# A change to a kernel

A Trainium2 kernel in raw Bass. Each change is traced through the code before it is run; then its result is given, and at the end why.

## The inputs

The reference program's inputs, by name, type and shape:

~~~text
x: float32 [4, 512, 128]
ctx_1024: float32 [4, 154, 128]
mask_BxS2_ff1: float32 [4, 154]
mask_Bx1xSxS2_ff0: float32 [4, 1, 512, 154]
L0_xattn_wq: float32 [128, 128]
L0_xattn_wk: float32 [128, 128]
L0_xattn_wv: float32 [128, 128]
L0_xattn_wo: float32 [128, 128]
L0_xattn_bo: float32 [128]
L0_xattn_ln_gamma: float32 [128]
L0_xattn_ln_beta: float32 [128]
L1_xattn_sa_wq: float32 [128, 128]
L1_xattn_sa_bq: float32 [128]
L1_xattn_sa_wk: float32 [128, 128]
L1_xattn_sa_bk: float32 [128]
L1_xattn_sa_wv: float32 [128, 128]
L1_xattn_sa_bv: float32 [128]
L1_xattn_sa_wo: float32 [128, 128]
L1_xattn_sa_bo: float32 [128]
L1_xattn_ca_wq: float32 [128, 128]
L1_xattn_ca_bq: float32 [128]
L1_xattn_ca_wk: float32 [128, 128]
L1_xattn_ca_bk: float32 [128]
L1_xattn_ca_wv: float32 [128, 128]
L1_xattn_ca_bv: float32 [128]
L1_xattn_ca_wo: float32 [128, 128]
L1_xattn_ca_bo: float32 [128]
L1_xattn_ln1_g: float32 [128]
L1_xattn_ln1_b: float32 [128]
L1_xattn_ln2_g: float32 [128]
L1_xattn_ln2_b: float32 [128]
L1_xattn_ln3_g: float32 [128]
L1_xattn_ln3_b: float32 [128]
L1_xattn_router_w: float32 [128, 8]
L1_xattn_router_b: float32 [8]
L1_xattn_e_w1: float32 [8, 128, 512]
L1_xattn_e_b1: float32 [8, 512]
L1_xattn_e_w2: float32 [8, 512, 128]
L1_xattn_e_b2: float32 [8, 128]
L2_xattn_ln1_g: float32 [128]
L2_xattn_ln1_b: float32 [128]
L2_xattn_ln2_g: float32 [128]
L2_xattn_ln2_b: float32 [128]
L2_xattn_ln3_g: float32 [128]
L2_xattn_ln3_b: float32 [128]
L2_xattn_a1_wq: float32 [128, 128]
L2_xattn_a1_wk: float32 [128, 128]
L2_xattn_a1_wv: float32 [128, 128]
L2_xattn_a1_wo: float32 [128, 128]
L2_xattn_a1_bo: float32 [128]
L2_xattn_a2_wq: float32 [128, 128]
L2_xattn_a2_wk: float32 [128, 128]
L2_xattn_a2_wv: float32 [128, 128]
L2_xattn_a2_wo: float32 [128, 128]
L2_xattn_a2_bo: float32 [128]
L2_xattn_ff_w1: float32 [128, 1024]
L2_xattn_ff_b1: float32 [1024]
L2_xattn_ff_w2: float32 [512, 128]
L2_xattn_ff_b2: float32 [128]
L2_xattn_d_q1: float32 [1]
L2_xattn_d_k1: float32 [1]
L2_xattn_d_v1: float32 [1]
L2_xattn_d_w1: float32 [1]
L2_xattn_d_q2: float32 [1]
L2_xattn_d_k2: float32 [1]
L2_xattn_d_v2: float32 [1]
L2_xattn_d_w2: float32 [1]
L3_xattn_ln1_w: float32 [128]
L3_xattn_ln2_w: float32 [128]
L3_xattn_Wq: float32 [128, 1024]
L3_xattn_Wk: float32 [128, 256]
L3_xattn_Wv: float32 [128, 256]
L3_xattn_Wo: float32 [1024, 128]
L3_xattn_Wgate: float32 [128, 512]
L3_xattn_Wup: float32 [128, 512]
L3_xattn_Wdown: float32 [512, 128]
~~~

## The kernel

This version passes the check below. Parts that the changes do not touch are left out, as marked.

~~~python
import concourse.bass as bass
import numpy as np
from concourse import mybir
from contextlib import ExitStack
B, TOKENS, CTX, D = 4, 512, 154, 128
P = 128
HEADS, HD = 16, 8
TILES = TOKENS // P
CTX_TAIL = CTX - P
GQ_HEADS, KV_HEADS, GQ_HD = 16, 4, 64
EXPERTS, FF = 8, 512
CH = FF // P
ROUND = 1.5 * 2.0 ** 23
HALF_ROUND = 1024.0
LOWEST = -1.0e30
GROUPS = HEADS // 4
PAIRS = HEADS // 2
SLOTS = 12
CODE_SLOTS = 8
STEPS = 32
QUANT_LAG, GROUPED_LAG = 3, 2
GROUPED = 16
COLS = ["L1_xattn_sa_bq", "L1_xattn_sa_bk", "L1_xattn_ca_bq", "L1_xattn_ca_bk",
        "L0_xattn_ln_gamma", "L0_xattn_ln_beta", "L1_xattn_ln1_g", "L1_xattn_ln1_b", "L1_xattn_ln2_g",
        "L1_xattn_ln2_b", "L2_xattn_ln1_g", "L2_xattn_ln1_b", "L2_xattn_ln2_g", "L2_xattn_ln2_b",
        "L2_xattn_ln3_g", "L2_xattn_ln3_b", "L3_xattn_ln1_w", "L3_xattn_ln2_w"]
ROWS = ["L1_xattn_sa_bv", "L1_xattn_ca_bv",
# ... lines 28 to 30 left out
ATTN_WEIGHTS = [pre + w for pre in ("L0_xattn_", "L1_xattn_sa_", "L1_xattn_ca_", "L2_xattn_a1_", "L2_xattn_a2_")
                for w in ("wq", "wk", "wv", "wo")]
STEPS_SIZES = ["L2_xattn_d_q1", "L2_xattn_d_k1", "L2_xattn_d_v1", "L2_xattn_d_w1",
               "L2_xattn_d_q2", "L2_xattn_d_k2", "L2_xattn_d_v2", "L2_xattn_d_w2"]
Q_TERMS = [0, 0, 1, 0, 2, 1, 1, 2]
K_TERMS = [0, 1, 0, 2, 0, 1, 2, 1]
STACK = len(Q_TERMS) * HD
STAGES = 9
L0, SELF, CROSS, MOE, QSELF, QCROSS, FF0, GQA, FF1 = range(STAGES)
EXACT_UNITS, QUANT_UNITS = range(0, 12), range(16, 24)
def stage(u):
    return u // B
def seq(u):
    return u % B
def is_cross(u):
    return stage(u) in (L0, CROSS, QCROSS)
def is_causal(u):
    return stage(u) == SELF
def exact_steps(u):
    return [(c, n) for c in range(PAIRS) for n in range(2 if is_cross(u) else TILES)]
def exact_batches(u):
    out = []
    for g in range(GROUPS):
        if is_cross(u):
            out.append((g, [[(j, 0, 0, 0)] for j in range(4)] + [[(None, 1, 0, 0)]]))
        else:
            out.append((g, [[(j, 0, 0, 0)] for j in range(4)]))
            out.append((g, [[(j, 1, P, 0), (j, 3, 3 * P, 3 * P)] for j in range(4)]))
            out.append((g, [[(j, 2, 2 * P, 0), (j + 1, 2, 2 * P, 2 * P)] for j in (0, 2)]))
    return out
STEP_BASE, BLOCKS, BATCHES, BATCH_BASE, FIRST_SLOT = {}, [], [], {}, {}
# ... lines 62 to 70 left out
EXACT_STEPS = steps_so_far
EXACT_SLOTS = len(BLOCKS)
PER = {u: (5 if is_cross(u) else 10) for u in EXACT_UNITS}
PER_GROUP = {u: len(exact_steps(u)) // GROUPS for u in EXACT_UNITS}
def next_group(u, g):
    return (u, g + 1) if g + 1 < GROUPS else (u + 1, 0) if u + 1 in EXACT_UNITS else None
def steps_in_slot(w):
    u, g = BLOCKS[w][:2]
    n = (w - FIRST_SLOT[u]) % PER[u]
    to = next_group(u, g)
    if to is None:
        return []
    v, h = to
    a, b = (min(PER_GROUP[v], PER_GROUP[v] * m // (PER[u] - 3)) for m in (n, n + 1))
    return [(v, h * PER_GROUP[v] + i) for i in range(a, b)]
def weigh_in_slot(w):
    if w >= 2 and (w - 1 == EXACT_SLOTS or w - 1 < EXACT_SLOTS and BLOCKS[w - 2][2] != BLOCKS[w - 1][2]):
        return BLOCKS[w - 2][2]
    return None
QUANT_BASE, QUANT_STEPS = {}, []
# ... lines 91 to 94 left out
QUANT_LAST = {QUANT_BASE[u + 1] + QUANT_LAG + 1: u for u in QUANT_UNITS}
def quant_step(n):
    u, n = QUANT_STEPS[n]
    return (u, n // 4, n % 2, 2 * (n // 2 % 2), 2) if is_cross(u) else (u, n // 8, n % 2, n // 2 % 4, 1)
def at(table, slot, *items):
    table.setdefault(slot, []).extend(items)
def schedule():
    exact, moe, quant, ff0, gqa, ff1 = {}, {}, {}, {}, {}, {}
    before = [("ctx", 0), ("x", 0), ("pads", 0), ("K", 0), ("Q", 0), ("kt", 0)]
    for u in EXACT_UNITS:
        f, per, nxt = FIRST_SLOT[u], PER[u], u + 1
# ... lines 106 to 157 left out
    for u in QUANT_UNITS:
        f, per = QUANT_BASE[u], QUANT_BASE[u + 1] - QUANT_BASE[u]
        if u == 16:
            for slot, name in ((0, "M4a"), (2, "M4b"), (4, "M5a"), (6, "M5b"), (8, "H")):
                at(quant, f + slot, (name, u - 1))
        else:
            for slot, name in zip((5, 6, 8) if per == 16 else (6, 8, 10), "WMH"):
                at(quant, f + slot, (name, u - 1))
        if u + 1 in QUANT_UNITS:
            for slot, name in zip((9, 11, 12) if per == 16 else (14, 18, 22), "QKV"):
                at(quant, f + slot, (name, u + 1))
    for slot, *items in ((0, ("W", 23), ("zg", 24)), (1, ("gK", 28, 0)), (2, ("M", 23)), (3, ("gK", 28, 1)), (4, ("H", 23)),
# ... lines 170 to 172 left out
        at(ff0, slot, *items)
    def queries(v, first, places):
        for n, place in enumerate(places):
            yield place, "gqb" if n % 2 else "gqa", v, first + n // 2
# ... lines 177 to 205 left out
SCHEDULE = schedule()
BEFORE, EXACT_ITEMS, MOE_ITEMS, QUANT_ITEMS, FF0_ITEMS, GQA_ITEMS, FF1_ITEMS, AFTER = SCHEDULE
THROUGH_MISC = {"ctx": 1, "x": 1, "K": 1, "Q": 1, "V": 1, "tops": 1, "N1": 1, "N2": 1,
                "W": 1, "H": 1, "cnc": 1, "R1": 1, "C": 1, "B": 1, "gK": 1, "gV": 1, "gqa": 1, "gqb": 1, "gt": 1, "Wt": 1}
def count_items():
    misc, m = {}, 0
    for table in SCHEDULE:
        for slot in sorted(table):
            for item in table[slot]:
                misc[item] = m
                m += THROUGH_MISC.get(item[0], 0)
        if table is BEFORE:
            misc[("tops", 0, 0)] = m
            m += 1
    return misc
MISC = count_items()
def out_of(*item):
    return MISC[item] + THROUGH_MISC[item[0]]
def norm_index(u, second=False):
    return u if u < 12 else 12 + 2 * (u - 12) + second if u < 16 else u + 4
HT_SCALE = ["L0_xattn_ln_gamma", "L1_xattn_ln1_g", "L1_xattn_ln2_g", "L2_xattn_ln1_g",
            "L2_xattn_ln2_g", "L2_xattn_ln3_g", "L3_xattn_ln1_w", "L3_xattn_ln2_w"]
HT_BIAS = ["L0_xattn_ln_beta", "L1_xattn_ln1_b", "L1_xattn_ln2_b", "L2_xattn_ln1_b",
           "L2_xattn_ln2_b", "L2_xattn_ln3_b"]
POST_NORMS = ["L0_xattn_ln_gamma", "L1_xattn_ln1_g", "L1_xattn_ln2_g", "L1_xattn_ln3_g"]
POST_BIAS = ["L0_xattn_ln_beta", "L1_xattn_ln1_b", "L1_xattn_ln2_b", "L1_xattn_ln3_b"]
NEXT_BIAS = ["L1_xattn_sa_bo", "L1_xattn_ca_bo", None, "L2_xattn_a1_bo", "L2_xattn_a2_bo", "L2_xattn_ff_b2"]
def build(nc, io, out):
    fp32, bf16, fp16, u32 = mybir.dt.float32, mybir.dt.bfloat16, mybir.dt.float16, mybir.dt.uint32
    ALU, ACT, AX = mybir.AluOpType, mybir.ActivationFunctionType, mybir.AxisListType
    ctx = ExitStack()
    with ctx:
        def sb(name, shape, dt=fp32):
            return ctx.enter_context(nc.sbuf_tensor(name, shape, dt))
        def sem(name):
            return ctx.enter_context(nc.semaphore(name))
        ident = sb("ident", [P, P])
        ident_half = sb("ident_half", [P, P], fp16)
        ident_bf = sb("ident_bf", [P, P], bf16)
        causalT = sb("causalT", [P, P], bf16)
        causal = sb("causal", [P, P], bf16)
# ... lines 247 to 297 left out
        arena = sb("arena", [P, 28992])
        def place(area, at):
            def put(shape, dt=fp32):
                size = int(np.prod(shape[1:])) * (4 if dt in (fp32, u32) else 2)
                size4 = (size + 3) // 4
                flat = area[:, at[0] // 4:at[0] // 4 + size4]
                at[0] += 4 * size4
                if dt != fp32:
                    flat = flat.bitcast(dt)
                flat = flat[:, 0:int(np.prod(shape[1:]))]
                names = "abcdef"[:len(shape) - 1]
                if len(shape) == 2:
                    return flat
                sizes_of = {n: z for n, z in zip(names[1:], shape[2:])}
                return flat.rearrange("p (" + " ".join(names) + ") -> p " + " ".join(names), **sizes_of)
            return put
        put = place(late, [0])
        k_half = put([P, 2, 2, PAIRS, TOKENS], bf16)
        put = place(late, [0])
        e_w1, e_w2 = put([P, EXPERTS, FF]), put([P, EXPERTS, CH, D])
        put = place(late, [0])
# ... lines 319 to 323 left out
        put = place(arena, [0])
# ... lines 325 to 343 left out
        put = place(arena, [0])
        e_h = put([P, 2, CH, TOKENS])
        quant_at = [16384]
        put = place(arena, quant_at)
        qT_codes, k4_codes = put([P, 2, TOKENS], bf16), put([P, 2, 4, TOKENS], bf16)
        v_quant, v_quant_tail = put([P, 2, TILES, HEADS, 32], bf16), put([P, 2, HEADS, 32], bf16)
        probs, codes = put([P, 2, 2, TOKENS]), put([P, 2, 2, TOKENS], fp16)
        pT_codes = put([P, CODE_SLOTS, TILES, 2 * P], bf16)
        q_round, k_round, v_round = put([P, TOKENS]), put([P, TOKENS]), put([P, TILES, D])
        ff_at = quant_at[0]
        put = place(arena, [ff_at])
        ff_h, ff_g = put([P, 2, CH, TOKENS]), put([P, 2, TOKENS])
        put = place(arena, [0])
        gq_oT = put([P, GQ_HEADS // 2, TOKENS])
        gq_qT, gq_kT = put([P, 2, GQ_HEADS // 2, TOKENS]), put([P, 2, KV_HEADS, CTX])
        gq_v, turn, k_turn = put([P, 2, 2, KV_HEADS * GQ_HD]), put([P, 2, TOKENS]), put([P, 2, CTX])
        gq_p = put([P, 2, 4, P])
        gqa_at = [ff_at]
        put = place(arena, gqa_at)
        gq_pT, gq_pT_tail = put([P, 2, 4, TOKENS]), put([P, 2, TOKENS])
        gq_exp_p, shifted, mask_add = put([P, 3, 4, CTX]), put([P, 3, 4, CTX]), put([P, 2, TILES, CTX])
        gq_p_tail = put([P, 2, TILES, 4, 32])
        score = [ctx.enter_context(nc.psum_tensor(f"score{i}", [P, 2, 512], fp32)) for i in range(2)]
        trans = [ctx.enter_context(nc.psum_tensor(f"trans{i}", [P, 512], fp32)) for i in range(2)]
        acc = ctx.enter_context(nc.psum_tensor("acc", [P, 512], fp32))
        misc = ctx.enter_context(nc.psum_tensor("misc", [P, 512], fp32))
        misc_t = misc[:, :].rearrange("p (t d) -> p t d", t=TILES)
        up_bank = [score[0][:, 0, :], score[0][:, 1, :], score[1][:, 0, :], score[1][:, 1, :]]
        scratch = {side: nc.dram_tensor(f"{side}_terms", [2 * HD, 3, PAIRS, TOKENS], bf16)
                   for side in "qk"}
        k_terms_ctx = nc.dram_tensor("k_terms_ctx", [2 * HD, 3, PAIRS, P + 32], bf16)
# ... lines 375 to 426 left out
        quant_top = sem("quant_top")
        quant_top_scaled = sem("quant_top_scaled")
        quant_exp = sem("quant_exp")
        quant_inv = sem("quant_inv")
        codes_ready = sem("codes_ready")
        codes_raised = sem("codes_raised")
        codes_copied = sem("codes_copied")
        pair_weighed = sem("pair_weighed")
        gate_raised = sem("gate_raised")
# ... lines 436 to 446 left out
        gq_inv = sem("gq_inv")
        gq_p_ready = sem("gq_p_ready")
        gq_p_raised = sem("gq_p_raised")
# ... lines 450 to 452 left out
        def whole(t):
            return t[tuple(slice(None) for _ in t.shape)]
        def col(name):
            n = COLS.index(name)
            return cols[:, n:n + 1]
        def row_all(name):
            return rows[:, ROWS.index(name):ROWS.index(name) + 1, :].to_broadcast([P, TILES, D])
        def w_of(u, n):
            at = 4 * (stage(u) if stage(u) < MOE else stage(u) - 1) + n
            return attn_w[:, at, :]
# ... lines 463 to 466 left out
        SEQUENCE_LOADS = 9
        with nc.Block() as once:
# ... lines 469 to 477 left out
            def _(sp):
                for dst, src in loads:
                    sp.dma_start(dst, src).then_inc(weights_in, 16)
# ... lines 481 to 498 left out
            @once.gpsimd
            def _(pool):
                nc.gpsimd.memset(ctx_in, 0.0)
                nc.gpsimd.memset(pad_col, 1.0).then_inc(ctx_in_cleared, 1)
# ... lines 503 to 512 left out
                nc.gpsimd.memset(ones_tail, 0.0).then_inc(cleared, 1)
                pool.wait_ge(cleared, 3)
                wide = v_cols.rearrange("p t (a i j) c -> p (t a) i j c", i=2, j=4)
                for i in range(2):
                    nc.gpsimd.memset(wide[:, :, i, :, 16 + HD * i:16 + HD * (i + 1)], 1.0)
            @once.vector
            def _(dve):
# ... lines 520 to 528 left out
                    for i in range(2):
                        at_col = i * (P + HD) + 32 * j + 16
                        nc.vector.memset(v_tail[rows_j, :, at_col:at_col + HD], 1.0)
                nc.vector.tensor_copy(ident_half[:, :], ident[:, :])
                nc.vector.tensor_copy(ident_bf[:, :], ident[:, :])
                nc.vector.tensor_copy(causal[:, :], causal_f)
                nc.vector.tensor_copy(causalT[:, :], causalT_f)
# ... lines 536 to 546 left out
        with nc.Block() as block:
            @block.sync
            def _(sp):
                for dst, src in [(e_b2[:, :], io["L1_xattn_e_b2"]), (ff_w1[:, :], io["L2_xattn_ff_w1"]),
                                 (ff_w2[:, :, :], io["L2_xattn_ff_w2"].rearrange("(c p) d -> p c d", p=P))]:
                    sp.dma_start(dst, src).then_inc(ff_in, 16)
                for u in EXACT_UNITS:
                    width = P + 32 if is_cross(u) else TOKENS
                    keys = (k_half_ctx if is_cross(u) else k_half)[:, u % 2, :, :, :]
                    for side, terms, done, stacked in (("k", K_TERMS, k_out, k_stacked), ("q", Q_TERMS, q_out, q_stacked)):
                        wide = width if side == "k" else TOKENS
                        terms_of = (k_terms_ctx if side == "k" and is_cross(u) else scratch[side]).ap()
                        sp.wait_ge(parts_ready, 2 * u + (1 if side == "k" else 2))
                        if u:
                            sp.wait_ge(stacked, 16 * 2 * len(terms) * u)
                        for t in range(3):
                            sp.dma_start(terms_of[:, t, :, :].rearrange("r c k -> c r k"), parts[side][:, t, 0:wide])                                .then_inc(done, 16)
                        sp.wait_ge(done, 48 * (u + 1))
                        if u >= 2:
                            sp.wait_ge(scoresT_ready, FIRST_SLOT[u - 1])
                        if u == SELF * B and side == "k":
                            sp.wait_ge(k_half_cleared, 1)
                        for s in range(2):
                            for n, term in enumerate(terms):
                                r = slice(s * STACK + n * HD, s * STACK + (n + 1) * HD)
                                dst = keys[r, s, :, :] if side == "k" else q_stack[r, u % 2, :, :]
                                sp.dma_start(dst, terms_of[s * HD:(s + 1) * HD, term, :, :]).then_inc(stacked, 16)
                    if u == 9:
                        sp.dma_start(e_w1, io["L1_xattn_e_w1"].rearrange("e d f -> d e f")).then_inc(expert_in, 16)
                        sp.dma_start(e_w2, io["L1_xattn_e_w2"].rearrange("e (c p) d -> p e c d", p=P))\
                            .then_inc(expert_in, 16)
                sp.wait_ge(down_raised, EXPERTS * B)
                for dst, src in [(rope, io["rope"]), (gq_wk, io["wk"]), (gq_wk_rot, io["wk_rot"]),
                                 (gq_wv, io["L3_xattn_Wv"]), (gq_wq, io["L3_xattn_Wq"]), (gq_wq_rot, io["wq_rot"]),
                                 (gq_wo, io["L3_xattn_Wo"].rearrange("(c p) d -> p c d", p=P)),
                                 (w_gate, io["L3_xattn_Wgate"]), (w_up, io["L3_xattn_Wup"]),
                                 (w_down, io["L3_xattn_Wdown"].rearrange("(c p) d -> p c d", p=P))]:
                    sp.dma_start(dst, src).then_inc(gqa_in, 16)
                for b in range(B):
                    if b >= 2:
                        sp.wait_ge(gq_top, GROUPED * (b - 1))
                    sp.dma_start(mask_add[:, b % 2, :, :],
                                 mask_dram[slice(b, b + 1), :, :, :].rearrange("a p t k -> p (a t) k"))\
                        .then_inc(mask_in[b], 16)
                for b in range(B):
                    sp.wait_ge(ff_added, B + b + 1)
                    sp.dma_start(out_dram[slice(b, b + 1), :, :, :].rearrange("a p t d -> p (a t) d"),
                                 y[:, (FF1 * B + b) % 2, :, :]).then_inc(out_written[b], 16)
                for b in range(B):
                    sp.wait_ge(out_written[b], 16)
            @block.tensor
            def _(pe):
                def to_misc(m):
                    if m:
                        pe.wait_ge(misc_read, m)
                def raise_context(src):
                    nc.tensor.transpose(misc[:, 0:P], src[:, 0, :], ident[:, :])
                    return nc.tensor.transpose(misc[:, P:CTX], src[0:CTX_TAIL, 1, :], ident[0:CTX_TAIL, 0:CTX_TAIL])
                def raise_tiles(src):
                    for t in range(TILES):
                        ins = nc.tensor.transpose(misc[:, t * P:(t + 1) * P], src[:, t, :], ident[:, :])
                    return ins
                def wait_features(u):
                    pe.wait_ge(misc_read, out_of("x", u) if stage(u) == L0 else out_of("H", u - B))
                def item(name, u, n=None):
# ... lines 612 to 625 left out
                    elif name == "K":
                        if is_cross(u):
                            pe.wait_ge(misc_read, out_of("ctx", b))
                            ins = nc.tensor.matmul(misc[:, 0:CTX], w_of(u, 1), ctxT[:, b, :], start=True, stop=True)
                        else:
# ... lines 631 to 817 left out
                def up(n):
                    e, c = n // CH % EXPERTS, n % CH
                    if n >= 4:
                        pe.wait_ge(up_done, n - 3)
                    b = n // CH // EXPERTS
                    if e == 0:
                        pe.wait_ge(misc_read, out_of("H", 8 + b))
                    nc.tensor.matmul(up_bank[n % 4], e_w1[:, e, c * P:(c + 1) * P], hT[:, b, :], start=True, stop=True)\
                        .then_inc(up_raised, 1)
                def down(n, half):
                    e = n % EXPERTS
                    if half == 0:
                        pe.wait_ge(up_done, (n + 1) * CH)
                        if n >= 2:
                            pe.wait_ge(down_added, n - 1)
                    for t in (2 * half, 2 * half + 1):
                        for c in range(CH):
                            ins = nc.tensor.matmul(trans[n % 2][:, t * D:(t + 1) * D], e_h[:, n % 2, c, t * P:(t + 1) * P],
                                                   e_w2[:, e, c, :], start=(c == 0), stop=(c == CH - 1))
                    if half:
                        ins.then_inc(down_raised, 1)
# ... lines 839 to 851 left out
                def scores_quant(i):
                    u, t, a, h, heads = quant_step(i)
                    n = CTX if is_cross(u) else TOKENS
                    if i == QUANT_BASE[u]:
                        pe.wait_ge(q_coded, u - 15)
                        pe.wait_ge(k_coded, u - 15)
                    if i >= 2:
                        pe.wait_ge(quant_exp, i - 1)
                    for z in range(heads):
                        for j in range(2):
                            r = 32 * (2 * a + j)
                            ins = nc.tensor.matmul(score[i % 2][:, j, z * n:(z + 1) * n],
                                                   qT_codes[r:r + 32, u % 2, t * P:(t + 1) * P],
                                                   k4_codes[r:r + 32, u % 2, h + z, 0:n], start=True, stop=True)
                    ins.then_inc(quant_scored, 1)
                def raise_codes(i):
                    u, t, a, h, heads = quant_step(i)
                    pe.wait_ge(codes_ready, i + 1)
                    if i >= 2:
                        pe.wait_ge(codes_copied, i - 1)
                    for k in range(TILES):
                        first = k % 2 * CTX + k // 2 * P if is_cross(u) else k * P
                        for j in range(2):
                            of = slice((2 * k + j) * P, (2 * k + j + 1) * P)
                            ins = nc.tensor.transpose(trans[i % 2][:, :].bitcast(fp16)[:, of],
                                                      codes[:, i % 2, j, first:first + P], ident_half[:, :])
                    ins.then_inc(codes_raised, 1)
                def weigh_pair(n):
                    u, t, _, first, heads = quant_step(2 * n)
                    pe.wait_ge(codes_copied, 2 * n + 2)
                    if 2 * n == QUANT_BASE[u]:
                        pe.wait_ge(v_coded, u - 15)
                        if u > 16:
                            pe.wait_ge(oT_ready, u - 16)
                    tiles = 2 if is_cross(u) else TILES
                    for z in range(heads):
                        i = first + z
                        for k in range(tiles):
                            vals = v_quant_tail[:, u % 2, :, :] if is_cross(u) and k else v_quant[:, u % 2, k, :, :]
                            for j in range(4):
                                ins = nc.tensor.matmul(acc[32 * j:32 * j + 32, P * t:P * (t + 1)], vals[:, 4 * j + i, :],
                                                       pT_codes[:, (2 * n + j // 2) % CODE_SLOTS, heads * k + z,
                                                                j % 2 * P:(j % 2 + 1) * P],
                                                       start=(i == 0 and k == 0), stop=(i == 3 and k == tiles - 1))
                    ins.then_inc(pair_weighed, 1)
                pe.wait_ge(up_done, EXPERTS * B * CH)
                pe.wait_ge(down_added, EXPERTS * B)
                for i in range(len(QUANT_STEPS) + QUANT_LAG + 1):
                    if i < len(QUANT_STEPS):
                        scores_quant(i)
                    if 0 <= i - QUANT_LAG < len(QUANT_STEPS):
                        raise_codes(i - QUANT_LAG)
                    if i > QUANT_LAG and (i - QUANT_LAG) % 2 == 0:
                        weigh_pair((i - QUANT_LAG) // 2 - 1)
                    for it in QUANT_ITEMS.get(i, ()):
                        item(*it)
                def feed_forward(first, items, w_g, w_u, w_d):
                    def downs(k):
                        n = k + first // CH
                        pe.wait_ge(ff_h_ready, (n + 1) * CH)
                        if n % B >= 2:
                            pe.wait_ge(ff_added, n - 1)
                        for t in range(TILES):
                            for c in range(CH):
                                ins = nc.tensor.matmul(trans[n % 2][:, t * D:(t + 1) * D],
                                                       ff_h[:, n % 2, c, t * P:(t + 1) * P], w_d[:, c, :],
                                                       start=(c == 0), stop=(c == CH - 1))
                        ins.then_inc(ff_down_raised, 1)
                    for s in range(B * CH):
                        n, k, c = first + s, s // CH, s % CH
                        if c == 0:
                            pe.wait_ge(misc_read, out_of("H", (20 if first == 0 else 28) + k))
                        if s >= 2:
                            pe.wait_ge(gate_ready, n - 1)
# ... lines 926 to 934 left out
                    downs(B - 1)
                pe.wait_ge(codes_copied, len(QUANT_STEPS))
                pe.wait_ge(quant_exp, len(QUANT_STEPS))
                feed_forward(0, FF0_ITEMS, ff_w1[:, FF:], ff_w1[:, 0:FF], ff_w2)
                def scores_grouped(i):
# ... lines 940 to 952 left out
                def raise_probs(v):
                    pe.wait_ge(gq_p_ready, v + 1)
                    if v >= 2:
                        pe.wait_ge(gq_copied["act" if v % 2 else "dve"], v // 2)
                    for h in range(4):
                        ins = nc.tensor.transpose(trans[v % 2][:, h * P:(h + 1) * P], gq_p[:, v % 2, h, :], ident[:, :])
                    ins.then_inc(gq_p_raised, 1)
# ... lines 960 to 1001 left out
            def _(act):
                def tail_four(src, done):
                    nc.scalar.copy(ctxT_tail4[:, :, 0:CTX_TAIL],
                                   src.unsqueeze(1).to_broadcast([P, 4, CTX_TAIL])).then_inc(tail4_ready, 1)
# ... lines 1006 to 1073 left out
                def copy_acc(u, half):
                    act.wait_ge(weighed, BATCH_BASE[u] + (2 if is_cross(u) else 6) * (half + 1))
                    if half == 0 and u:
                        act.wait_ge(misc_raised, out_of("N2", u - 1))
                    nc.scalar.copy(acc_sb[half], acc[:, :]).then_inc(acc_copied, 1)
# ... lines 1079 to 1099 left out
                def expert(n):
                    act.wait_ge(up_raised, n + 1)
                    e = n // CH
                    if e >= 2:
                        act.wait_ge(down_raised, e - 1)
                    nc.scalar.activation(e_h[:, e % 2, n % CH, :], up_bank[n % 4], ACT.Gelu,
                                         bias=b1_cols[:, n % (EXPERTS * CH):n % (EXPERTS * CH) + 1]).then_inc(up_done, 1)
# ... lines 1107 to 1115 left out
                def of_step(z, i):
                    u, t, a, h, heads = quant_step(i)
                    z = z[:, :].rearrange("p (t x j i) -> p t x j i", x=2, j=2, i=4)[:, t, a, :, h:h + heads]
                    return z if heads > 1 else z.rearrange("p j i -> p (j i)")
                for i in range(len(QUANT_STEPS)):
# ... lines 1121 to 1124 left out
                    nc.scalar.activation(of_step(minus_top, i), of_step(top_score, i), ACT.Copy,
                                         scale=exp_scale[:, of:of + 1]).then_inc(quant_top_scaled, 1)
                    if i >= 2:
                        act.wait_ge(codes_ready, i - 1)
                    act.wait_ge(quant_top_scaled, i + 1)
                    for j in range(2):
                        for z in range(heads):
                            at_col = t * HEADS + 4 * (2 * a + j) + h + z
                            of = slice(z * width, (z + 1) * width)
                            ins = nc.scalar.activation(probs[:, i % 2, j, of], score[i % 2][:, j, of], ACT.Exp,
                                                       bias=minus_top[:, at_col:at_col + 1],
                                                       scale=exp_scale[:, stage(u) - QSELF:stage(u) - QSELF + 1],
                                                       accum_out=total[:, at_col:at_col + 1])
                    ins.then_inc(quant_exp, 1)
                    for it in QUANT_ITEMS.get(i, ()):
                        item(*it)
                def gates(first, items, func):
                    for s in range(B * CH):
                        n, c = first + s, s % CH
                        act.wait_ge(gate_raised, n + 1)
                        if n >= 2:
                            act.wait_ge(ff_h_ready, n - 1)
                        bias = ffb_cols[:, CH + c:CH + c + 1] if first == 0 else 0.0
                        nc.scalar.activation(ff_g[:, n % 2, :], score[0][:, n % 2, :], func, bias=bias)\
                            .then_inc(gate_ready, 1)
                        for it in items.get(s, ()):
                            item(*it)
                gates(0, FF0_ITEMS, ACT.Gelu)
                def copy_probs(v):
                    act.wait_ge(gq_p_raised, v + 1)
                    g, t = v // TILES, v % TILES
                    if g >= 2:
                        act.wait_ge(gq_weighed, 2 * g - 2)
                    nc.scalar.copy(gq_pT[:, g % 2, :, t * P:(t + 1) * P],
                                   trans[v % 2][:, :].rearrange("p (h q) -> p h q", h=4)).then_inc(gq_copied["act"], 1)
                for i in range(GROUPED * B + 8):
                    if i < GROUPED * B:
# ... lines 1162 to 1187 left out
            def _(dve):
                order = [0]
                def then(ins):
                    order[0] += 1
                    ins.then_inc(dve_order, 1)
                    dve.wait_ge(dve_order, order[0])
# ... lines 1194 to 1222 left out
                def split(side, width):
                    src, p3 = {"q": q_full, "k": k_full}[side], parts[side]
                    then(nc.vector.tensor_tensor(src[:, 0:width], src[:, 0:width], p3[:, 0, 0:width], ALU.subtract))
                    then(nc.vector.tensor_copy(p3[:, 1, 0:width], src[:, 0:width]))
                    nc.vector.tensor_tensor(p3[:, 2, 0:width], src[:, 0:width], p3[:, 1, 0:width], ALU.subtract)\
                        .then_inc(parts_ready, 1)
                def spread_values(u, dst, src, i, j=None):
                    r = slice(src.start_partition(), src.start_partition() + src.shape[0])
                    def heads(z):
                        z = z.rearrange("p (a i j d) -> p a i j d", a=2, i=2, j=4)
                        return z[:, :, i, :, :] if j is None else z[:, :, :, j, :]
                    if stage(u) == L0:
                        return nc.vector.tensor_copy(dst, heads(src))
                    name = ("L1_xattn_sa_bv", "L1_xattn_ca_bv")[stage(u) - 1]
                    return nc.vector.tensor_tensor(dst, heads(src), heads(rows[r, ROWS.index(name), :]), ALU.add)
                def rounded(dst, src, size, rows_n=P):
                    then(nc.vector.tensor_scalar(dst, src, inv_sizes[0:rows_n, size:size + 1], ROUND, ALU.mult, ALU.add))
                    then(nc.vector.tensor_scalar(dst, dst, ROUND - 128.0, ROUND + 127.0, ALU.max, ALU.min))
# ... lines 1241 to 1449 left out
                def top_exact(u, i):
                    c, n = exact_steps(u)[i]
                    at_step = STEP_BASE[u] + i
                    dve.wait_ge(scores_ready, at_step + 1)
                    tops = minus_top[:, :].rearrange("p (t h) -> p h t", h=HEADS)[:, 2 * c:2 * c + 2, :]
                    if is_cross(u):
                        dst = tops[:, :, 2 * n:2 * n + 2]
                        src = score[at_step % 2][:, :, 0:2 * CTX].rearrange("p s (j k) -> p s j k", j=2)
                    else:
                        dst, src = tops[:, :, n], score[at_step % 2][:, :, 0:P * (n + 1)]
                    nc.vector.tensor_reduce(dst, src, axis=AX.X, op=ALU.max, negate=True).then_inc(top_ready, 1)
                def split_tops(u, g):
                    tops = minus_top[:, :].rearrange("p (t h) -> p t h", h=HEADS)[:, :, 4 * g:4 * g + 4]
                    to = top_cols[:, g % 2, :, :, :]
                    dve.wait_ge(top_ready, STEP_BASE[u] + PER_GROUP[u] * (g + 1))
                    if GROUPS * u + g >= 2:
                        two_before = GROUPS * u + g - 2
                        dve.wait_ge(misc_raised, out_of("tops", two_before // GROUPS, two_before % GROUPS))
                    then(nc.vector.tensor_copy(to[:, :, :, 0], tops))
                    then(nc.vector.tensor_tensor(top_left, tops, to[:, :, :, 0], ALU.subtract))
                    then(nc.vector.tensor_copy(to[:, :, :, 1], top_left))
                    nc.vector.tensor_tensor(to[:, :, :, 2], top_left, to[:, :, :, 1], ALU.subtract).then_inc(top_split, 1)
                for it in BEFORE[0]:
                    item(*it)
# ... lines 1474 to 1498 left out
                def of_step(z, i):
                    u, t, a, h, heads = quant_step(i)
                    z = z[:, :].rearrange("p (t x j i) -> p t x j i", x=2, j=2, i=4)[:, t, a, :, h:h + heads]
                    return z if heads > 1 else z.rearrange("p j i -> p (j i)")
                def copy_codes(i):
                    dve.wait_ge(codes_raised, i + 1)
                    if i >= CODE_SLOTS:
                        dve.wait_ge(pair_weighed, (i - CODE_SLOTS) // 2 + 1)
                    nc.vector.tensor_scalar(pT_codes[:, i % CODE_SLOTS, :, :].rearrange("p k q -> p (k q)"),
                                            trans[i % 2][:, :].bitcast(fp16)[:, 0:2 * P * TILES],
                                            -HALF_ROUND, 255.0, ALU.add, ALU.min).then_inc(codes_copied, 1)
                quant_steps = len(QUANT_STEPS)
                for i in range(quant_steps + QUANT_LAG + 2):
                    if i < quant_steps:
                        src = score[i % 2][:, :, :]
                        if is_cross(QUANT_STEPS[i][0]):
                            src = src[:, :, 0:2 * CTX].rearrange("p j (z k) -> p j z k", z=2)
                        dve.wait_ge(quant_scored, i + 1)
                        nc.vector.tensor_reduce(of_step(top_score, i), src, axis=AX.X, op=ALU.max,
                                                negate=True).then_inc(quant_top, 1)
                    if 1 <= i < quant_steps + 1:
                        t, v_ = of_step(total, i - 1), of_step(inv_total, i - 1)
                        dve.wait_ge(quant_exp, i)
                        if is_cross(QUANT_STEPS[i - 1][0]):
                            then(nc.vector.tensor_scalar(t, t, sizes[:, 7:8], None, ALU.mult))
# ... lines 1524 to 1526 left out
                    if i in QUANT_LAST:
                        u = QUANT_LAST[i]
                        dve.wait_ge(pair_weighed, QUANT_BASE[u + 1] // 2)
                        of = stage(u) - QSELF
                        nc.vector.tensor_scalar(oT[:, :], acc[:, :], out_scale[:, of:of + 1], None, ALU.mult)\
                            .then_inc(oT_ready, 1)
                    for it in QUANT_ITEMS.get(i, ()):
                        item(*it)
                def feed_forward(first, items):
                    for s in range(B * CH):
                        n, c = first + s, s % CH
# ... lines 1538 to 1553 left out
                def copy_probs(v):
                    dve.wait_ge(gq_p_raised, v + 1)
                    g, t = v // TILES, v % TILES
                    if g >= 2:
                        dve.wait_ge(gq_weighed, 2 * g - 2)
                    nc.vector.tensor_copy(gq_pT[:, g % 2, :, t * P:(t + 1) * P],
                                          trans[v % 2][:, :].rearrange("p (h q) -> p h q", h=4))\
                        .then_inc(gq_copied["dve"], 1)
# ... lines 1562 to 1595 left out
            def _(pool):
                order = [0]
                def then(ins):
                    order[0] += 1
                    ins.then_inc(pool_order, 1)
                    pool.wait_ge(pool_order, order[0])
                def deviations(n):
                    pool.wait_ge(stats_ready, n + 1)
                    nc.gpsimd.tensor_tensor(rstd[:, :], spread[:, :], minus_half[:, :], ALU.pow).then_inc(rstd_ready, 1)
                def based(u, name):
                    return nc.gpsimd.tensor_tensor(x[:, seq(u), :, :], x[:, seq(u), :, :], row_all(name), ALU.add)
                def item(name, u, n=None):
# ... lines 1608 to 1649 left out
                    elif name in ("M", "M4b") and u < 16:
# ... lines 1651 to 1653 left out
                        based(u, POST_BIAS[stage(u)]).then_inc(x_ready, 1)
                        pool.wait_ge(x_ready, k + 1)
                    elif name in ("M", "M5b") and u < 24:
                        k = norm_index(u, True)
                        pool.wait_ge(normed_ready, TILES * (k + 1))
                        based(u, NEXT_BIAS[stage(u)]).then_inc(x_ready, 1)
                        pool.wait_ge(x_ready, k + 1)
                    elif name == "cna":
                        pool.wait_ge(ctx_stats_ready, b + 1)
                        nc.gpsimd.tensor_tensor(ctx_rstd[:, :], ctx_spread[:, :], minus_half[:, 0:2], ALU.pow)\
                            .then_inc(ctx_rstd_ready, 1)
                    elif name == "zv":
                        pool.wait_ge(misc_raised, out_of("W", 11))
                        nc.gpsimd.memset(v_quant.rearrange("p a t h c -> p (a t h c)").bitcast(fp32), 0.0)
                        nc.gpsimd.memset(v_quant_tail.rearrange("p a h c -> p (a h c)").bitcast(fp32), 0.0)\
                            .then_inc(v_quant_cleared, 1)
                        pool.wait_ge(v_quant_cleared, 1)
                    elif name == "zg":
                        pool.wait_ge(misc_raised, out_of("W", 23))
                        nc.gpsimd.memset(gq_p_tail, 0.0).then_inc(gq_p_cleared, 1)
                        pool.wait_ge(gq_p_cleared, 1)
                    elif name == "gqb":
                        pool.wait_ge(misc_read, out_of("gqb", u, n))
                        nc.gpsimd.tensor_tensor(gq_qT[:, b % 2, n, :], gq_qT[:, b % 2, n, :], turn[:, n % 2, :], ALU.add)\
                            .then_inc(gq_q_ready, 1)
# ... lines 1679 to 1682 left out
                def of_step(z, i):
                    u, t, a, h, heads = quant_step(i)
                    z = z[:, :].rearrange("p (t x j i) -> p t x j i", x=2, j=2, i=4)[:, t, a, :, h:h + heads]
                    return z if heads > 1 else z.rearrange("p j i -> p (j i)")
                quant_steps = len(QUANT_STEPS)
                for i in range(quant_steps + 1):
                    if i:
                        u, t, a, h, heads = quant_step(i - 1)
                        width = CTX if is_cross(u) else TOKENS
                        pool.wait_ge(quant_inv, i)
                        if not is_cross(u):
                            then(nc.gpsimd.tensor_scalar(of_step(inv_total, i - 1), of_step(inv_total, i - 1),
                                                         inv_sizes[:, 3:4], None, ALU.mult))
                        if i >= 3:
                            pool.wait_ge(codes_raised, i - 2)
                        for j in range(2):
                            for z in range(heads):
                                at_col = t * HEADS + 4 * (2 * a + j) + h + z
                                of = slice(z * width, (z + 1) * width)
                                ins = nc.gpsimd.tensor_scalar(codes[:, (i - 1) % 2, j, of], probs[:, (i - 1) % 2, j, of],
                                                              inv_total[:, at_col:at_col + 1], HALF_ROUND, ALU.mult, ALU.add)
                        ins.then_inc(codes_ready, 1)
                    for it in QUANT_ITEMS.get(i, ()):
                        item(*it)
# ... lines 1707 to 1709 left out
                for i in range(GROUPED * B + 8):
                    if 1 <= i < GROUPED * B + 1:
                        v = i - 1
                        g, t = v % GROUPED // TILES, v % TILES
                        pool.wait_ge(gq_inv, i)
                        if v >= 2:
                            pool.wait_ge(gq_p_raised, v - 1)
                        if t == 0 and v >= 2 * TILES:
                            before = v // TILES - 2
                            pool.wait_ge(misc_raised, out_of("gt", 28 + before // GROUPS, before % GROUPS))
                        at_col = t * HEADS + 4 * g
                        inv = inv_total[:, at_col:at_col + 4].unsqueeze(2)
# ... lines 1722 to 1731 left out
def constants():
# ... lines 1733 to 1747 left out
    c["expert_no"] = np.tile(np.arange(EXPERTS, dtype=np.float32), (P, 1))
# ... lines 1749 to 1751 left out
    angle = np.tile(angle, (1, P // half)).T
# ... lines 1753 to 1755 left out
def turned(w):
    return np.ascontiguousarray(w.reshape(D, -1, 2, GQ_HD // 2)[:, :, ::-1, :].reshape(D, -1))
def twice(w):
    return np.ascontiguousarray(np.tile(w.reshape(D, KV_HEADS, 1, GQ_HD), (1, 1, 2, 1)).reshape(D, KV_HEADS, 2 * GQ_HD))
def kernel(**inputs):
# ... lines 1761 to 1775 left out
    io = {n: nc.dram_tensor("in_" + n, z.shape, mybir.dt.from_np(z.dtype), kind="ExternalInput").ap()
          for n, z in arrays.items()}
    out = nc.dram_tensor("out", (B, TOKENS, D), mybir.dt.float32, kind="ExternalOutput").ap()
# ... lines 1779 to 1781 left out
~~~

## The check

Each version is built for the chip and then run in the instruction-level simulator with its race detector on. The run must end, and the outputs must be finite and agree with the reference within bounds. A version can fail by a data race, a semaphore race, a deadlock, NaN or inf, wrong values, a read of memory that it has not written, or a refusal by the build. The simulator fills memory that was never written with NaN and refuses most reads of bytes that still belong to an earlier tile.

## Change 1, to the kernel above

~~~diff
--- before.py
+++ after.py
@@ -18,7 +18,8 @@
 SLOTS = 12
 CODE_SLOTS = 8
 STEPS = 32
-QUANT_LAG, GROUPED_LAG = 3, 2
+CODE_SOURCES = 4
+QUANT_LAG, GROUPED_LAG = 5, 2
 GROUPED = 16
 COLS = ["L1_xattn_sa_bq", "L1_xattn_sa_bk", "L1_xattn_ca_bq", "L1_xattn_ca_bk",
         "L0_xattn_ln_gamma", "L0_xattn_ln_beta", "L1_xattn_ln1_g", "L1_xattn_ln1_b", "L1_xattn_ln2_g",
@@ -161,7 +162,7 @@
             for slot, name in ((0, "M4a"), (2, "M4b"), (4, "M5a"), (6, "M5b"), (8, "H")):
                 at(quant, f + slot, (name, u - 1))
         else:
-            for slot, name in zip((5, 6, 8) if per == 16 else (6, 8, 10), "WMH"):
+            for slot, name in zip((7, 8, 10) if per == 16 else (7, 9, 11), "WMH"):
                 at(quant, f + slot, (name, u - 1))
         if u + 1 in QUANT_UNITS:
             for slot, name in zip((9, 11, 12) if per == 16 else (14, 18, 22), "QKV"):
@@ -240,7 +241,6 @@
         def sem(name):
             return ctx.enter_context(nc.semaphore(name))
         ident = sb("ident", [P, P])
-        ident_half = sb("ident_half", [P, P], fp16)
         ident_bf = sb("ident_bf", [P, P], bf16)
         causalT = sb("causalT", [P, P], bf16)
         causal = sb("causal", [P, P], bf16)
@@ -347,8 +347,14 @@
         put = place(arena, quant_at)
         qT_codes, k4_codes = put([P, 2, TOKENS], bf16), put([P, 2, 4, TOKENS], bf16)
         v_quant, v_quant_tail = put([P, 2, TILES, HEADS, 32], bf16), put([P, 2, HEADS, 32], bf16)
-        probs, codes = put([P, 2, 2, TOKENS]), put([P, 2, 2, TOKENS], fp16)
-        pT_codes = put([P, CODE_SLOTS, TILES, 2 * P], bf16)
+        probs = put([P, 2, 2, TOKENS])
+        pT_at = quant_at[0]
+        pT_codes = put([P, CODE_SLOTS, 2 * TILES, P], bf16)
+        put = place(arena, [pT_at])
+        pT_raised = put([P, CODE_SLOTS, 2 * TILES, P], fp16)
+        put = place(arena, [0])
+        codes = put([P, CODE_SOURCES, 2, TOKENS], fp16)
+        put = place(arena, quant_at)
         q_round, k_round, v_round = put([P, TOKENS]), put([P, TOKENS]), put([P, TILES, D])
         ff_at = quant_at[0]
         put = place(arena, [ff_at])
@@ -364,9 +370,11 @@
         gq_exp_p, shifted, mask_add = put([P, 3, 4, CTX]), put([P, 3, 4, CTX]), put([P, 2, TILES, CTX])
         gq_p_tail = put([P, 2, TILES, 4, 32])
         score = [ctx.enter_context(nc.psum_tensor(f"score{i}", [P, 2, 512], fp32)) for i in range(2)]
-        trans = [ctx.enter_context(nc.psum_tensor(f"trans{i}", [P, 512], fp32)) for i in range(2)]
+        trans_pair = ctx.enter_context(nc.psum_tensor("trans", [P, 2, 512], fp32))
+        trans = [trans_pair[:, i, :] for i in range(2)]
         acc = ctx.enter_context(nc.psum_tensor("acc", [P, 512], fp32))
         misc = ctx.enter_context(nc.psum_tensor("misc", [P, 512], fp32))
+        quant_score = score + [trans_pair]
         misc_t = misc[:, :].rearrange("p (t d) -> p t d", t=TILES)
         up_bank = [score[0][:, 0, :], score[0][:, 1, :], score[1][:, 0, :], score[1][:, 1, :]]
         scratch = {side: nc.dram_tensor(f"{side}_terms", [2 * HD, 3, PAIRS, TOKENS], bf16)
@@ -427,9 +435,9 @@
         quant_top = sem("quant_top")
         quant_top_scaled = sem("quant_top_scaled")
         quant_exp = sem("quant_exp")
+        codes_turned = [sem(f"codes_turned{i}") for i in range(CODE_SLOTS)]
         quant_inv = sem("quant_inv")
         codes_ready = sem("codes_ready")
-        codes_raised = sem("codes_raised")
         codes_copied = sem("codes_copied")
         pair_weighed = sem("pair_weighed")
         gate_raised = sem("gate_raised")
@@ -529,7 +537,6 @@
                     for i in range(2):
                         at_col = i * (P + HD) + 32 * j + 16
                         nc.vector.memset(v_tail[rows_j, :, at_col:at_col + HD], 1.0)
-                nc.vector.tensor_copy(ident_half[:, :], ident[:, :])
                 nc.vector.tensor_copy(ident_bf[:, :], ident[:, :])
                 nc.vector.tensor_copy(causal[:, :], causal_f)
                 nc.vector.tensor_copy(causalT[:, :], causalT_f)
@@ -583,6 +590,14 @@
                                  (w_down, io["L3_xattn_Wdown"].rearrange("(c p) d -> p c d", p=P))]:
                     sp.dma_start(dst, src).then_inc(gqa_in, 16)
                 for b in range(B):
+                    if b == 2:
+                        for i in range(len(QUANT_STEPS)):
+                            sp.wait_ge(codes_ready, i + 1)
+                            if i >= CODE_SLOTS:
+                                sp.wait_ge(pair_weighed, (i - CODE_SLOTS) // 2 + 1)
+                            sp.dma_start_transpose(pT_raised[:, i % CODE_SLOTS, :, :],
+                                                   codes[:, i % CODE_SOURCES, :, :].rearrange("p j k -> p (j k)"))\
+                                .then_inc(codes_turned[i % CODE_SLOTS], 16)
                     if b >= 2:
                         sp.wait_ge(gq_top, GROUPED * (b - 1))
                     sp.dma_start(mask_add[:, b % 2, :, :],
@@ -855,27 +870,15 @@
                     if i == QUANT_BASE[u]:
                         pe.wait_ge(q_coded, u - 15)
                         pe.wait_ge(k_coded, u - 15)
-                    if i >= 2:
-                        pe.wait_ge(quant_exp, i - 1)
+                    if i >= 3:
+                        pe.wait_ge(quant_exp, i - 2)
                     for z in range(heads):
                         for j in range(2):
                             r = 32 * (2 * a + j)
-                            ins = nc.tensor.matmul(score[i % 2][:, j, z * n:(z + 1) * n],
+                            ins = nc.tensor.matmul(quant_score[i % 3][:, j, z * n:(z + 1) * n],
                                                    qT_codes[r:r + 32, u % 2, t * P:(t + 1) * P],
                                                    k4_codes[r:r + 32, u % 2, h + z, 0:n], start=True, stop=True)
                     ins.then_inc(quant_scored, 1)
-                def raise_codes(i):
-                    u, t, a, h, heads = quant_step(i)
-                    pe.wait_ge(codes_ready, i + 1)
-                    if i >= 2:
-                        pe.wait_ge(codes_copied, i - 1)
-                    for k in range(TILES):
-                        first = k % 2 * CTX + k // 2 * P if is_cross(u) else k * P
-                        for j in range(2):
-                            of = slice((2 * k + j) * P, (2 * k + j + 1) * P)
-                            ins = nc.tensor.transpose(trans[i % 2][:, :].bitcast(fp16)[:, of],
-                                                      codes[:, i % 2, j, first:first + P], ident_half[:, :])
-                    ins.then_inc(codes_raised, 1)
                 def weigh_pair(n):
                     u, t, _, first, heads = quant_step(2 * n)
                     pe.wait_ge(codes_copied, 2 * n + 2)
@@ -890,8 +893,7 @@
                             vals = v_quant_tail[:, u % 2, :, :] if is_cross(u) and k else v_quant[:, u % 2, k, :, :]
                             for j in range(4):
                                 ins = nc.tensor.matmul(acc[32 * j:32 * j + 32, P * t:P * (t + 1)], vals[:, 4 * j + i, :],
-                                                       pT_codes[:, (2 * n + j // 2) % CODE_SLOTS, heads * k + z,
-                                                                j % 2 * P:(j % 2 + 1) * P],
+                                                       pT_codes[:, (2 * n + j // 2) % CODE_SLOTS, j % 2 * TILES + tiles * z + k, :],
                                                        start=(i == 0 and k == 0), stop=(i == 3 and k == tiles - 1))
                     ins.then_inc(pair_weighed, 1)
                 pe.wait_ge(up_done, EXPERTS * B * CH)
@@ -899,8 +901,6 @@
                 for i in range(len(QUANT_STEPS) + QUANT_LAG + 1):
                     if i < len(QUANT_STEPS):
                         scores_quant(i)
-                    if 0 <= i - QUANT_LAG < len(QUANT_STEPS):
-                        raise_codes(i - QUANT_LAG)
                     if i > QUANT_LAG and (i - QUANT_LAG) % 2 == 0:
                         weigh_pair((i - QUANT_LAG) // 2 - 1)
                     for it in QUANT_ITEMS.get(i, ()):
@@ -1131,7 +1131,7 @@
                         for z in range(heads):
                             at_col = t * HEADS + 4 * (2 * a + j) + h + z
                             of = slice(z * width, (z + 1) * width)
-                            ins = nc.scalar.activation(probs[:, i % 2, j, of], score[i % 2][:, j, of], ACT.Exp,
+                            ins = nc.scalar.activation(probs[:, i % 2, j, of], quant_score[i % 3][:, j, of], ACT.Exp,
                                                        bias=minus_top[:, at_col:at_col + 1],
                                                        scale=exp_scale[:, stage(u) - QSELF:stage(u) - QSELF + 1],
                                                        accum_out=total[:, at_col:at_col + 1])
@@ -1501,16 +1501,15 @@
                     z = z[:, :].rearrange("p (t x j i) -> p t x j i", x=2, j=2, i=4)[:, t, a, :, h:h + heads]
                     return z if heads > 1 else z.rearrange("p j i -> p (j i)")
                 def copy_codes(i):
-                    dve.wait_ge(codes_raised, i + 1)
-                    if i >= CODE_SLOTS:
-                        dve.wait_ge(pair_weighed, (i - CODE_SLOTS) // 2 + 1)
-                    nc.vector.tensor_scalar(pT_codes[:, i % CODE_SLOTS, :, :].rearrange("p k q -> p (k q)"),
-                                            trans[i % 2][:, :].bitcast(fp16)[:, 0:2 * P * TILES],
+                    of = i % CODE_SLOTS
+                    dve.wait_ge(codes_turned[of], 16 * (i // CODE_SLOTS + 1))
+                    nc.vector.tensor_scalar(pT_codes[:, of, :, :].rearrange("p k q -> p (k q)"),
+                                            pT_raised[:, of, :, :].rearrange("p k q -> p (k q)"),
                                             -HALF_ROUND, 255.0, ALU.add, ALU.min).then_inc(codes_copied, 1)
                 quant_steps = len(QUANT_STEPS)
                 for i in range(quant_steps + QUANT_LAG + 2):
                     if i < quant_steps:
-                        src = score[i % 2][:, :, :]
+                        src = quant_score[i % 3][:, :, :]
                         if is_cross(QUANT_STEPS[i][0]):
                             src = src[:, :, 0:2 * CTX].rearrange("p j (z k) -> p j z k", z=2)
                         dve.wait_ge(quant_scored, i + 1)
@@ -1693,13 +1692,15 @@
                         if not is_cross(u):
                             then(nc.gpsimd.tensor_scalar(of_step(inv_total, i - 1), of_step(inv_total, i - 1),
                                                          inv_sizes[:, 3:4], None, ALU.mult))
-                        if i >= 3:
-                            pool.wait_ge(codes_raised, i - 2)
+                        if i - 1 >= CODE_SOURCES:
+                            turned = i - 1 - CODE_SOURCES
+                            pool.wait_ge(codes_turned[turned % CODE_SLOTS], 16 * (turned // CODE_SLOTS + 1))
                         for j in range(2):
                             for z in range(heads):
                                 at_col = t * HEADS + 4 * (2 * a + j) + h + z
                                 of = slice(z * width, (z + 1) * width)
-                                ins = nc.gpsimd.tensor_scalar(codes[:, (i - 1) % 2, j, of], probs[:, (i - 1) % 2, j, of],
+                                to = slice(z * 2 * P, z * 2 * P + width)
+                                ins = nc.gpsimd.tensor_scalar(codes[:, (i - 1) % CODE_SOURCES, j, to], probs[:, (i - 1) % 2, j, of],
                                                               inv_total[:, at_col:at_col + 1], HALF_ROUND, ALU.mult, ALU.add)
                         ins.then_inc(codes_ready, 1)
                     for it in QUANT_ITEMS.get(i, ()):
~~~

### Trace

1. The hunks, in order.
- Constants: `CODE_SOURCES = 4` is new; `QUANT_LAG` goes from 3 to 5.
- Schedule: W, M, H of the previous unit move to slots 7, 8, 10 (per 16) or 7, 9, 11 (per 32).
- `ident_half` and its copy are dropped.
- Arena: `codes` leaves the quant run and goes to byte 0 with four slots; `pT_codes` becomes [P, 8, 8, 128]; `pT_raised` (fp16) lies on the same bytes.
- PSUM: `trans` becomes one two-bank tensor, also the third entry of `quant_score`.
- Semaphores: eight `codes_turned` replace `codes_raised`.
- SP: a loop of `dma_start_transpose` before mask load 2.
- PE: scores use `i % 3`; `raise_codes` and its call go; `weigh_pair` has a new block index.
- ACT and DVE read `quant_score[i % 3]`; `copy_codes` reads `pT_raised`.
- Pool writes `codes[:, (i - 1) % 4, j, to]` and waits on `codes_turned`.

2. Does the removed block leave a wait behind? `codes_raised` was waited on by DVE in `copy_codes` and by Pool; both waits are replaced. `ident_half` has no printed reader left. The local name `turned` shadows a module function only inside the Pool body, where no printed call needs that function. Closed for the printed lines.

3. Three score buffers. Step 2 writes `trans_pair`, last used by MoE `down`. PE has `pe.wait_ge(down_added, EXPERTS * B)` before the loop, so DVE has finished with those banks. Step 3 rewrites score[0] after `quant_exp` reaches 1, which means exp of step 0 is done; that exp follows the DVE maximum through the `quant_top` and `quant_top_scaled` chain (partly left out). Step 5 waits for 3, so exp of step 2 is done. At the end `pe.wait_ge(quant_exp, len(QUANT_STEPS))` precedes the feed-forward use of `trans`. Each matmul still lies in one bank. Closed.

4. Transposing DMA. The source is [128, 1024] fp16 and the destination [128, 8, 128] fp16 in SBUF, issued from SP. The Trainium skill's DMA page asks for HWDGE, a 2-byte dtype, partitions in multiples of 16 and an SBUF destination; all hold. It also warns against two transposing streams; only SP transposes in the printed lines.

5. Layout. Block b = 4j + k holds keys of half j in self units; in cross units z starts at column 256z, so block 4j + 2z + k. `weigh_pair` reads `j % 2 * TILES + tiles * z + k`, which agrees. In cross units columns 154 to 255 are not rewritten, but QSELF units come first and fill all 512 columns in all four sources, so the bytes are written and finite. The tail of V is cleared by "zv" before use. Closed.

6. Slots and semaphores. Transpose 8 reuses slot 0 after `pair_weighed` reaches 1, which needs copies 0 and 1; the second 16 on `codes_turned[0]` therefore comes after DVE met the first. Pool at step 4 waits for transpose 0 at 16; transpose 8 cannot be issued before Pool makes code 8. Each wait has one set of increments. In `copy_codes`, `pT_codes` and `pT_raised` coincide exactly and are both 2-byte, so each element is read and rewritten in place. Closed.

7. Could the longer lag deadlock? PE weighs pair n at slot 2n + 7. The last pair of a unit falls at the boundary plus 5, and DVE takes `oT` at boundary + `QUANT_LAG` + 1 = 6. The next unit's first `weigh_pair` is at boundary + 7, with W after it in that slot. Transpose i needs a pair weighed at slot i − 1 at the latest. The DVE call of `copy_codes` is in left-out lines, and item bodies are left out too. No cycle shows in the printed waits.

8. `codes` at byte 0 takes 4·2·512·2 = 8192 bytes, over `e_h`. Its first write follows the first score, which PE issues after all `down` work. `gq_oT` over the same bytes belongs to the later grouped stage. Closed on the printed chain.

9. What does removing `codes` from the run do to what follows? From 16384: `qT_codes` 2048 gives 18432; `k4_codes` 8192 gives 26624; `v_quant` 8192 gives 34816; its tail 2048 gives 36864; `probs` 8192 gives 45056; `pT_codes` 16384 gives 61440; the three round buffers, 2048 each, give 67584. So `ff_at = quant_at[0]` is 67584; earlier it was 71680.

10. The grouped-stage run starts at 0 and is not moved: `gq_oT` 16384; `gq_qT` 32768 gives 49152; `gq_kT` 2·4·154·4 = 4928 gives 54080; `gq_v` 4096 gives 58176; `turn` 4096 gives 62272; `k_turn` 1232 gives 63504; `gq_p` 2·4·128·4 = 4096 gives 67600. That is 16 bytes beyond the new `ff_at`. `place(arena, gqa_at)` puts `gq_pT` at 67584. So `gq_p[:, 1, 3, 124:128]` and `gq_pT[:, 0, 0, 0:4]` are now the same bytes. Before, 71680 left a gap.

11. Are both live together? `raise_probs(1)` on PE transposes `gq_p[:, v % 2, h, :]` with v = 1, h = 3, reading bytes 67584 to 67599. It waits for `gq_p_ready` 2; the copy clause starts at v = 2. `copy_probs(0)` on DVE writes `gq_pT[:, 0, :, 0:128]`, and its h = 0 part writes the same bytes; v = 0 is even, so DVE takes it. It waits only for `gq_p_raised` 1, which `raise_probs(0)` gives.
Neither printed wait orders that read with that write. The Pool write of `gq_p` for v = 1, whose statement is left out, waits on `gq_inv` 2 and has no wait on the copy of v = 0 either.

12. Does it recur? For v = 3, `raise_probs(3)` waits for `gq_copied["act"]` 1, which says nothing about weighing of group 0. Odd-v codes 3 and 5 are again put on those bytes while `gq_pT` slot 0 must hold group 0 for `weigh_grouped` (left out). Four entries of head 0 would be overwritten, so values would also suffer; the unordered pair comes before the comparison.

13. Remaining: the arena end falls by 4096 bytes, so there is room. `mask_add` moves to 102848, still above `ff_g`'s end at 88064.

14. Forecast: the transposing DMA, the third score pair and the lag hold on the printed lines. The shrunken quant run pulls `ff_at` 16 bytes into `gq_p`, and the grouped stage then has a PE read and a DVE write of the same SBUF bytes with no order between them. A data race is the expected first failure, with wrong values behind it.

Verdict before the run: it fails with a data race (chance of passing: 6 in 100).

### Result

The version failed with a data race.

~~~text
RaceCondition: Single-core race (core 0)
WRITE(arena) without proper synchronization with prior op WRITE(arena) which is DVE instruction #2246, but this WRITE is only synchronized with DVE instructions through #2245.
Prior Instruction I-18712 : DVE TensorCopy wait:S[gq_p_raised]>=1 out=[dt.float32@arena_set+16896:[[28992, 128], [512, 4], [1, 128]]] in=[dt.float32@trans_set:[[1024, 128], [1, 512]]]  update:S[gq_copied_dve]++1
Current Instruction I-21390 :  PL TensorTensor wait:S[gq_inv]>=2 out=[dt.float32@arena_set+16388:[[28992, 128], [1, 512]]] in=[dt.float32@arena_set+22632:[[28992, 128], [154, 4], [1, 128]], dt.float32@inv_total_set+16:[[64, 128], [1, 4], [0, 128]]] op=AluOpType.mult 
~~~

## Trying a fix

Steps 10 and 11 found this. The prior DVE TensorCopy starts `gq_pT` at word 16896; the current Pool write, `gq_p` slot 1, covers words 16388 to 16899. Four words coincide. `gq_pT` needs a start beyond `gq_p`; moving `ff_at` itself moves both `gq_pT` and `ff_h`.

~~~diff
--- before.py
+++ after.py
@@ -357,5 +357,5 @@
         put = place(arena, quant_at)
         q_round, k_round, v_round = put([P, TOKENS]), put([P, TOKENS]), put([P, TILES, D])
-        ff_at = quant_at[0]
+        ff_at = quant_at[0] + 4096
         put = place(arena, [ff_at])
         ff_h, ff_g = put([P, 2, CH, TOKENS]), put([P, 2, TOKENS])
~~~

`ff_at` returns to byte 71680, 4080 bytes above the end of `gq_p`, so the two writes touch no common word. The grouped run takes 44288 bytes and ends at 115968, exactly the 28992 words of `arena`. The feed-forward and grouped addresses are again those of the passing kernel. What remains is a fault that the race hid, chiefly wrong values from the new transposed layout, which the trace found consistent. Chance of passing: 90 in 100.

The patched version passed the check.

The patched version passes, so in the simulator the clearance above `gq_p` suffices and no fault stood behind the race; it was not run on a chip. The patch cures the fault and keeps the whole change, giving up only the 4096 bytes that moving `codes` had freed. Raising `gqa_at` alone would separate the reported pair. That `ff_h` also needs the move is not shown by any run.

## Why change 1 failed

The deciding rule is the code's own arena arithmetic: overlaid runs may share bytes only where something orders their users, and `gq_p` and `gq_pT` have no such order. Before the change the size of `codes` kept their runs apart.

A chip could be harmed too (not run). `raise_probs(2)` waits for copy 0, and `raise_probs(3)` follows it on PE. If the Pool write for v = 3 lands after copy 0, it destroys `gq_pT` entries of group 0. That does damage if group 0 is weighed after its fourth tile; `weigh_grouped` is left out.

The trace in hindsight. The forecast was right, and steps 9 and 10 decided it. Step 11 put the PE read against the DVE write first and the Pool write second; the message names the Pool write and the DVE copy, over the same bytes. What step 11 said of the Pool wait rested partly on a left-out statement, and the message bears it out. Step 7 rested on left-out lines for `copy_codes` and the items. The patched version keeps the transposing DMA, the third score pair and the lag of 5, which settles those doubts for the simulator only. The wrong values of step 12 would come from the same overlap, which the patched version does not have.

To carry over. When a buffer leaves one of several overlaid runs in an arena, add up in bytes the end of every other run that lives beside what is placed from that run's end, since the removed buffer's size may have been their only clearance.
